# A change to a kernel

A Trainium2 kernel in raw Bass. Each change is traced through the code before it is run; then its result is given, and at the end why.

## The inputs

The reference program's inputs, by name, type and shape:

~~~text
x: float32 [6250, 256]
src: int32 [200000]
dst: int32 [200000]
edge_weight: float32 [200000]
L0_gnn_weight: float32 [256, 256]
L0_gnn_bias: float32 [256]
L0_mix_Wq: float32 [256, 256]
L0_mix_bq: float32 [256]
L0_mix_Wk: float32 [256, 256]
L0_mix_bk: float32 [256]
L0_mix_Wv: float32 [256, 256]
L0_mix_bv: float32 [256]
L0_mix_Wo: float32 [256, 256]
L0_mix_bo: float32 [256]
L0_mix_W1: float32 [256, 1024]
L0_mix_b1: float32 [1024]
L0_mix_W2: float32 [1024, 256]
L0_mix_b2: float32 [256]
L0_mix_ln1_g: float32 [256]
L0_mix_ln1_b: float32 [256]
L0_mix_ln2_g: float32 [256]
L0_mix_ln2_b: float32 [256]
L0_ffn_gamma: float32 [256]
L0_ffn_beta: float32 [256]
L0_ffn_Wr: float32 [256, 8]
L0_ffn_br: float32 [8]
L0_ffn_W1: float32 [8, 256, 512]
L0_ffn_b1: float32 [8, 512]
L0_ffn_W2: float32 [8, 512, 256]
L0_ffn_b2: float32 [8, 256]
~~~

## The kernel

This version passes the check below. Parts that the changes do not touch are left out, as marked.

~~~python
import concourse.bass as bass
from concourse import mybir
from contextlib import ExitStack
F32 = mybir.dt.float32
BF16 = mybir.dt.bfloat16
F16 = mybir.dt.float16
F32R = mybir.dt.float32r
I32 = mybir.dt.int32
U32 = mybir.dt.uint32
ALU = mybir.AluOpType
ACT = mybir.ActivationFunctionType
AX = mybir.AxisListType.X
ds = bass.ds
P = 128
N = 6250
NE = 200000
D = 256
# ... lines 18 to 26 left out
NB = -(-N // P)
LASTN = N - (NB - 1) * P
GB = 4
# ... lines 30 to 42 left out
RUN = 16
KP = 104
NF = 6
# ... lines 46 to 50 left out
ROOM = STREAMS * (RUN - 1)
GT = 2
GS = GT * P
HALF_G = 4
HT = HALF_G * GT
NG = (NE + NB * (ROOM + GS - 1)) // GS
WIN = 8
SLOTS = -(-NG // (2 * HALF_G)) * 2
NG = SLOTS * HALF_G
BODY = 2 * WIN
BODIES = SLOTS // BODY
REST = SLOTS - BODIES * BODY
assert BODIES == FULL + 1 and REST == 2
# ... lines 64 to 70 stand in the diff
ZW0 = NSLOT * RECW // (P * ZERO_DMAS)
DUMP = 2048
assert KP * RUN <= DUMP
TOPK = 2
CAP = NB * P + P
NTILE = (TOPK * NB * P + E * (P - 1)) // P
ZW = D + E + 4
TOK = D + E
# ... lines 79 to 82 left out
def wait(eng, sem, value, passed=None):
    eng.wait_ge(sem, value)
def wait_apart(eng, sem, value, passed):
    eng.wait_ge(sem, value)
    eng.sem_inc(passed, 1)
class Chain:
    def __init__(self, eng, sem, passed=None):
        self.eng, self.sem, self.base, self.off, self.k, self.passed = eng, sem, 0, 0, 0, passed
    def __call__(self, ins, apart=False):
        self.k += 1
        ins.then_inc(self.sem, 1)
        (wait_apart if apart else wait)(self.eng, self.sem, self.off + (self.base + self.k), self.passed)
# ... lines 95 to 112 left out
    body(0, GB, GB, False)
    over_turns(eng, chain, 1, FULL - 1, per, lambda i: body(i, GB, GB, True))
    body(FULL - 1, GB, 1, True)
    body(FULL, 1, 0, True)
    body(FULL + 1, 0, 0, False)
def over_bodies(eng, chain, per, body):
    body(0, 0, GB, GB, BODY)
    over_turns(eng, chain, 1, FULL - 1, per, lambda n: body(n, GB, GB, GB, BODY))
# ... lines 121 to 127 stand in the diff
            W1, b1, W2, b2, ln1_g, ln1_b, ln2_g, ln2_b, gamma, beta, Wr, br, eW1, eb1, eW2, eb2, out):
    support = nc.dram_tensor("support", (NB * P, D), F32).ap()
    slots = nc.dram_tensor("slots", (NSLOT + STREAMS * DUMP, RECW), BF16).ap()
    xnb = nc.dram_tensor("xnb", (NB * P, D), F32).ap()
    resid = nc.dram_tensor("resid", (NB * P, D), F32).ap()
    agg = nc.dram_tensor("agg", (NB * P, D), F32).ap()
    routed = nc.dram_tensor("routed", (E * CAP + P, ZW), F32).ap()
    total = nc.dram_tensor("total", (CAP, D), F32).ap()
    ctx = ExitStack()
    with ctx:
        def sem(name):
            return ctx.enter_context(nc.semaphore(name))
        def alloc(stack, name, shape, dt=F32):
            return stack.enter_context(nc.sbuf_tensor(name, shape, dt))
        ident = alloc(ctx, "ident", [P, P])
        iota_row = alloc(ctx, "iota_row", [P, P])
        ones = alloc(ctx, "ones", [P, P])
        eps_col = alloc(ctx, "eps_col", [P, 1])
        ps = [ctx.enter_context(nc.psum_tensor(f"ps{i}", [P, 512], F32)) for i in range(8)]
        early = ExitStack()
# ... lines 148 to 157 left out
        blockones = alloc(early, "blockones", [P, P])
        mv = alloc(early, "mv", [P, NB, 2])
        rstd = alloc(early, "rstd", [P, NB])
        kvbd = alloc(early, "kvbd", [P, KC, P])
        ksum = alloc(early, "ksum", [P, KC])
        ksel = alloc(early, "ksel", [P, KC, P])
        stats = alloc(early, "stats", [P, GB, 6])
        gmv = alloc(early, "gmv", [P, GB, 2])
# ... lines 166 to 173 stand in the diff
        iota_b = alloc(sorting, "iota_b", [P, NB, CH], BF16)
        iota_k = alloc(sorting, "iota_k", [P, KP, CH], BF16)
        iota_r = alloc(sorting, "iota_r", [P, RUN, CH], BF16)
        before = alloc(sorting, "before", [P, JT, JT, CH], BF16)
        fresh = alloc(sorting, "fresh", [P, CH, NB + 1])
        k16 = alloc(sorting, "k16", [P, 2])
        zeros = alloc(sorting, "zeros", [P, ZW0], BF16)
        bkt = alloc(sorting, "bkt", [P, ECP], BF16)
# ... lines 182 to 197 left out
        gcount = alloc(sorting, "gcount", [P, NB])
# ... lines 199 to 209 left out
        low_b = alloc(sorting, "low_b", [P, BATCH], BF16)
        high_b = alloc(sorting, "high_b", [P, BATCH], BF16)
        xin = alloc(sorting, "xin", [P, GB, D])
        xn1 = alloc(sorting, "xn1", [P, GB, D])
        xnT1 = alloc(sorting, "xnT1", [P, KC, GB * P])
        kraw = alloc(sorting, "kraw", [P, 2, D])
        kneg = alloc(sorting, "kneg", [P, 2, D])
        kphi = alloc(sorting, "kphi", [P, 2, D])
# ... lines 218 to 224 stand in the diff
        t_low = [alloc(early, f"t_low{a}", [P, WT]) for a in range(2)]
# ... lines 226 to 232 stand in the diff
        xb2 = alloc(early, "xb2", [P, GB, D])
        xnT = alloc(early, "xnT", [P, KC, GB * P])
        qneg = alloc(early, "qneg", [P, KC, GB * P])
        qphi = alloc(early, "qphi", [P, KC, GB * P])
        attnT = alloc(early, "attnT", [P, KC, GB * P])
# ... lines 238 to 250 stand in the diff
        fore = ExitStack()
        work = alloc(fore, "work", [P, 4, GB * D])
        fore.close()
        h_pre = [alloc(late, f"h_pre{q}", [P, H])[:, :] for q in range(2)]
        h_act = [alloc(late, f"h_act{q}", [P, H])[:, :] for q in range(2)]
        h_s = [[alloc(late, f"h_s{n}{q}", [P, H], F32R)[:, :] for q in range(2)] for n in range(2)]
        zT = alloc(late, "zT", [P, KC, GB * P])
        zx = [alloc(late, f"zx{r}", [P, GB, ZW]) for r in range(2)]
# ... lines 259 to 323 left out
        gspan_done = sem("gspan_done")
        gcol_done = sem("gcol_done")
# ... lines 326 to 345 left out
        kvbd_done = sem("kvbd_done")
        iota_done = sem("iota_done")
        flags_done = sem("flags_done")
        flags_summed = sem("flags_summed")
        dest_done = sem("dest_done")
        xa_in = sem("xa_in")
        xf_in = sem("xf_in")
        conv_done = sem("conv_done")
# ... lines 354 to 360 stand in the diff
        tr2_done = sem("tr2_done")
        trc2_done = sem("trc2_done")
        q_done = sem("q_done")
        qneg_done = sem("qneg_done")
        qexp_done = sem("qexp_done")
        qphi_done = sem("qphi_done")
        att_done = sem("att_done")
        attn_done = sem("attn_done")
# ... lines 369 to 431 left out
        def _(sp):
# ... lines 433 to 438 left out
            def load_x(to, g, nb, done):
                if nb == GB:
                    sp.dma_start(to[:, :, :], x[ds(g * (GB * P), GB * P), :].rearrange("(t p) d -> p t d", p=P)).then_inc(done, 16)
# ... lines 442 to 464 left out
            def load_slots(w, a, groups):
                sp.dma_start(raws[a][:, 0:groups, :, :].rearrange("p g t c -> p g (t c)"),
                             table[:, ds(w * (WIN * HALF_G), groups), :]).then_inc(raw_in[a], 16)
            load_slots(0, 0, WIN * HALF_G)
            load_x(xa, 0, GB, xa_in)
            load_slots(1, 1, WIN * HALF_G)
# ... lines 471 to 473 left out
            def body(n, prev, cur, nxt, count):
# ... lines 475 to 477 left out
                if cur:
                    sp.wait_ge(conv_done, n * 2 + 1)
                    load_slots(n * 2 + 2, 0, WIN * HALF_G if nxt else REST * HALF_G)
                if prev:
                    sp.wait_ge(mix_done, n)
                    sp.dma_start(resid[ds(n * (GB * P) - GB * P, prev * P), :].rearrange("(t p) d -> p t d", p=P),
# ... lines 484 to 486 left out
                if nxt:
                    sp.wait_ge(conv_done, n * 2 + 2)
                    load_slots(n * 2 + 3, 1, WIN * HALF_G)
                    sp.wait_ge(xnb_ready, n + 2)
                    sp.dma_start(xnb[ds(n * (GB * P) + GB * P, nxt * P), :].rearrange("(t p) d -> p t d", p=P),
                                 xb2[:, 0:nxt, :]).then_inc(xnb_stored, 16)
            over_bodies(sp, None, 0, body)
            def stage_expert(e):
                for n, (a, chunks) in enumerate(((eW1, KC), (eW2, HC))):
                    sp.dma_start(stage[:, 2 * (e % 2) + n, :].rearrange("p (c n) -> p c n", c=chunks),
                                 a[e, :, :].rearrange("(c p) n -> p c n", p=P)).then_inc(stage_in[e % 2], 16)
# ... lines 498 to 504 stand in the diff
            FIRST = 2 * GB
            def store_sums(k, lo, hi):
                sp.dma_start(agg[lo * P:hi * P, :].rearrange("(t p) d -> p t d", p=P), R[:, lo:hi, :]).then_inc(agg_stored[k], 16)
            store_sums(0, GB, FIRST)
            for n, a in enumerate((gamma, beta)):
                sp.dma_start(lrow_b[:, n, :], a.partition_broadcast(P)).then_inc(late_in, 16)
            sp.dma_start(br_b[:, :], br.partition_broadcast(P)).then_inc(late_in, 16)
            sp.dma_start(router_f[:, :, :], Wr.rearrange("(c p) n -> p c n", p=P)).then_inc(late_in, 16)
# ... lines 513 to 548 left out
            def load_tile(i, s):
                row = sp.value_load(row_i[0:1, ds(i, 1)], min_val=0, max_val=E * CAP)
                sp.dma_start(zt[s][:, :], routed[ds(row, P), :]).then_inc(zt_in[s], 16)
# ... lines 552 to 564 left out
        def _(pool):
            seq = Chain(pool, pool_seq)
            pool.memset(zeros[:, :], 0.0).then_inc(z_ready, 1)
            pool.memset(ones_bf[:, :], 1.0)
            seq(pool.memset(ones[:, :], 1.0))
            pool.affine_select(out=tri_bf[:, :], in_=ones_bf[:, :], compare_op=ALU.is_gt, fill=0.0, base=0,
                               pattern=[[1, P]], channel_multiplier=-1)
            pool.iota(iota_row[:, :], [[1, P]], base=0, channel_multiplier=0, allow_small_or_imprecise_dtypes=True)
            pool.iota(k16[:, 1:2], [[0, 1]], base=0, channel_multiplier=RUN, allow_small_or_imprecise_dtypes=True)
# ... lines 574 to 579 stand in the diff
            pool.iota(iota_r[:, :, :], [[1, RUN], [0, CH]], base=0, channel_multiplier=0, allow_small_or_imprecise_dtypes=True)
            pool.memset(before[:, :, :, :], 0.0)
            seq(pool.memset(fresh[:, :, :], 1.0))
            for j in range(1, JT):
                pool.memset(before[:, j, 0:j, :], 1.0)
            pool.memset(fresh[:, :, 0:1], 0.0)
            pool.memset(nrun[:, :, 0:1], 0)
            for s in range(STREAMS):
                for c in range(s, CH + STREAMS, STREAMS):
                    pool.memset(runs[:, c, NB:NB + 1], float(NSLOT + s * DUMP))
# ... lines 590 to 592 left out
            seq(pool.affine_select(out=bv3, in_=ones[:, :].rearrange("p (h d) -> p h d", d=DH), compare_op=ALU.is_ge,
                                   fill=0.0, base=0, pattern=[[-DH, P // DH], [0, DH]], channel_multiplier=1))
            pool.affine_select(out=bv3, in_=bv3, compare_op=ALU.is_ge, fill=0.0, base=DH - 1,
# ... lines 596 to 616 left out
            pool.iota(iota_g, [[1, NG]], base=0, channel_multiplier=0, allow_small_or_imprecise_dtypes=True).then_inc(iota_done, 1)
            def body(n, prev, cur, nxt, count):
                for s in range(count):
                    a, h = s // WIN % 2, s % 2
                    if s % WIN == 0:
                        wait_apart(pool, conv_done, n * 2 + (s // WIN + 1), pool_passed)
                    if s >= 2 or not (isinstance(n, int) and n == 0):
                        wait_apart(pool, summed, n * (BODY * HALF_G) + (s - 1) * HALF_G, pool_passed)
                    for j in range(HT):
                        col = (s % WIN) * HT + j
                        pool.indirect_dma_start(
                            out=rows[h][:, j, :], out_offset=None, in_=support,
# ... lines 629 to 635 stand in the diff
            pool.affine_select(out=tri_l[:, :], in_=ones[:, :], compare_op=ALU.is_gt, fill=0.0, base=0,
                               pattern=[[1, P]], channel_multiplier=-1)
            pool.iota(empty[:, TOK:TOK + 1].bitcast(I32), [[0, 1]], base=NB * P, channel_multiplier=1)
            pool.iota(tok_all[:, :], [[P, NB]], base=0, channel_multiplier=1)
            pool.iota(part_col[:, :], [[0, 1]], base=0, channel_multiplier=1, allow_small_or_imprecise_dtypes=True)
            seq(pool.iota(first_row[:, :], [[CAP, E]], base=0, channel_multiplier=0, allow_small_or_imprecise_dtypes=True))
            pool.sem_inc(const_l, 1)
            pool.dma_start(routed[E * CAP:E * CAP + P, :], empty[:, :]).then_inc(empty_in, 16)
# ... lines 644 to 671 left out
        def _(pe):
# ... lines 673 to 677 left out
                return onehot[k][:, j, :, :].rearrange("p b c -> p (b c)")
            def add_counts(i):
                for k in range(2):
                    pe.wait_ge(oh_done, i * 2 + (k + 1))
                    for j in range(JT):
                        last = pe.matmul(counts, lhsT=ones_bf[:, :], rhs=flat(k, j), start=False, stop=False, skip_group_check=True)
                    last.then_inc(oh_read, 1)
            over_turns(pe, None, 0, PAIRS, 0, add_counts)
# ... lines 686 to 694 stand in the diff
                    for j in range(nb):
                        last = pe.transpose(ps[banks[c]][:, j * P:(j + 1) * P], source[:, j, c * P:(c + 1) * P], ident[:, :])
                last.then_inc(done, 1)
            def ranks(q, k):
                pe.wait_ge(oh_done, q + (NQ + 1))
                if not (isinstance(q, int) and q == 0):
                    pe.wait_ge(t1v_done, q)
                for j in range(JT):
# ... lines 703 to 706 left out
            def sort(q, k):
                pe.wait_ge(op_done, q + 1)
                for c in range(CH):
                    half, o = c // (CH // 2), c % (CH // 2) * (RUN * NF)
                    if o == 0 and not (isinstance(q, int) and q == 0):
                        pe.wait_ge(rec_done, q * 2 + (half - 1))
                    for j in range(JT):
                        last = pe.matmul(ps[2 + half][0:KP, o:o + RUN * NF], lhsT=piece[:, j, :, c], rhs=spread[:, j, :, :, c],
# ... lines 715 to 758 left out
                    products(i, 3)
                    accumulate(i, 2, nb)
                if nxt:
                    turn(i + 1, nxt)
                sort(i * 2 + 1, 1)
            pe.wait_ge(mixw_in, 16 * MIXW_DMAS)
            ranks(0, 0)
            turn(0, GB)
# ... lines 767 to 776 stand in the diff
                h = s % 2
                first_one = isinstance(n, int) and n == 0
                pe.wait_ge(hot_done, n * BODY + (s + 1))
                pe.wait_ge(gathered[h], n * (BODY // 2 * 16 * HT) + (s // 2 + 1) * (16 * HT))
                for q in range(HALF_G):
                    if s or not first_one:
                        pe.wait_ge(carried, n * (BODY * HALF_G) + (s - 1) * HALF_G + (q + 1))
                    for t in range(GT):
# ... lines 785 to 823 left out
            def contracted(n, j, nb):
                if j == 0:
                    pe.wait_ge(relu_done, n * FC + FC)
                for f in range(FC):
                    last = pe.matmul(ps[6 + j // 2][:, (j % 2) * D:(j % 2 + 1) * D], lhsT=uT[:, f, j * P:(j + 1) * P],
# ... lines 829 to 831 left out
            def body(n, prev, cur, nxt, count):
                for s in range(count):
                    sum_half(n, s)
                    if cur:
# ... lines 836 to 841 left out
                        if s == 8:
                            pe.wait_ge(h1_done, n + 1)
                            transposes(cur, h1, (6, 7), trh_done)
# ... lines 845 to 858 left out
            def turned(g, nb):
                pe.wait_ge(z_done, g + 1)
                for c in range(KC):
                    for j in range(nb):
                        last = pe.transpose(ps[c][:, j * P:(j + 1) * P], zx[g % 4][:, j, c * P:(c + 1) * P], ident[:, :])
# ... lines 864 to 870 left out
            def ranked(g, nb):
# ... lines 872 to 874 left out
                pe.matmul(ps[3][:, GB * E:(GB + nb) * E], lhsT=ones[:, :], rhs=row, start=True, stop=True).then_inc(rank_done, 1)
# ... lines 876 to 882 left out
            def tz(turns, i, s):
# ... lines 884 to 886 left out
                for c in range(KC):
                    last = pe.transpose(ps[7 * q][:, c * P:(c + 1) * P], zt[s][:, c * P:(c + 1) * P], ident[:, :])
                last.then_inc(tz_done, 1)
            def up(i, s):
                q = s % 2
                e = pe.value_load(expert_i[0:1, ds(i, 1)], min_val=0, max_val=E - 1)
                pe.wait_ge(tlo_done, i + (1 + SLACK))
                pe.wait_ge(b1_done, i + (SLACK - 1))
                for c in range(KC):
                    last = split_product(ps[1 + q][:, :], lambda n: z_s[n][q][:, c, :],
                                         lambda n: w_all[:, ds(e, 1), n, 0, c * H:(c + 1) * H].rearrange("p e n -> p (e n)"),
                                         c == 0, c == KC - 1)
                last.then_inc(up_done, 1)
            def th(i, s):
# ... lines 901 to 903 left out
                for f in range(HC):
                    last = pe.transpose(ps[3 + q][:, f * P:(f + 1) * P], h_act[q][:, f * P:(f + 1) * P], ident[:, :])
                last.then_inc(th_done, 1)
            def down(i, s):
                q = s % 2
                e = pe.value_load(expert_i[0:1, ds(i, 1)], min_val=0, max_val=E - 1)
                pe.wait_ge(hlo_done, i + (1 + SLACK))
                pe.wait_ge(y_done, i + (SLACK - 1))
                for f in range(HC):
                    last = split_product(ps[5 + q][:, 0:D], lambda n: h_s[n][q][:, f * P:(f + 1) * P],
                                         lambda n: w_all[:, ds(e, 1), n, 1, f * D:(f + 1) * D].rearrange("p e n -> p (e n)"),
# ... lines 915 to 934 left out
        def _(act):
# ... lines 936 to 939 left out
            def copy_transposed(n, nb, banks, wait, to, done):
                T = nb * P
                act.wait_ge(wait, n + 1)
                for c in range(KC):
                    last = act.activation(to[:, c, 0:T], ps[banks[c]][:, 0:T], ACT.Copy)
                last.then_inc(done, 1)
            def pack(q, k):
                for half in range(2):
                    act.wait_ge(sorted_, q * 2 + (half + 1))
                    if half == 0 and not (isinstance(q, int) and q < 2):
                        for s in range(STREAMS):
                            act.wait_ge(scattered[s], q * (16 * CH // STREAMS) - 16 * CH // STREAMS)
                    act.activation(rec[k][0:KP, half * (CH // 2):(half + 1) * (CH // 2), :, 0:NF],
                                   ps[2 + half][0:KP, 0:CH // 2 * RUN * NF].rearrange("p (c r f) -> p c r f", r=RUN, f=NF),
                                   ACT.Copy).then_inc(rec_done, 1)
# ... lines 955 to 957 left out
            def take(i, j, nb):
# ... lines 959 to 961 left out
                act.activation(sup_sb[:, j, :], ps[7][:, 0:D], ACT.Copy).then_inc(sup_read, 1)
                if j == nb - 1:
                    act.wait_ge(sup_read, i * GB + nb)
                    act.dma_start(support[ds(i * (GB * P), nb * P), :].rearrange("(t p) d -> p t d", p=P),
# ... lines 966 to 982 left out
                if nb > 1:
                    take(i, 3, nb)
                    keys(i, 3)
                if nxt:
                    copy_transposed(i + 1, nxt, (4, 7), tr_done, xnT1, trc_done)
                    take(i + 1, 0, nxt)
            deviate(0, GB)
            copy_transposed(0, GB, (4, 7), tr_done, xnT1, trc_done)
# ... lines 991 to 1010 stand in the diff
                    if cur and s == 1:
                        for hh in range(KC):
                            act.wait_ge(qneg_done, n * KC + (hh + 1))
                            act.activation(qneg[:, hh, 0:cur * P], qneg[:, hh, 0:cur * P], ACT.Exp).then_inc(qexp_done, 1)
                    if cur and s == 6:
                        act.wait_ge(var1_done, n + 1)
                        act.activation(grs[:, 0:cur], gmv[:, 0:cur, 1], ACT.Sqrt, bias=eps_col[:, 0:1]).then_inc(std1_done, 1)
                    if cur and s == 8:
                        copy_transposed(n, cur, (6, 7), trh_done, hT, trhc_done)
                    if cur and 9 <= s < 12:
                        for f in ((0, 1, 2), (3, 4, 5), (6, 7))[s - 9]:
                            act.wait_ge(ff1_done, n * FC + (f + 1))
                            act.activation(uT[:, f, 0:cur * P], ps[4 + f % 2][:, 0:cur * P], ACT.Relu,
# ... lines 1024 to 1028 left out
            def high_parts(e):
                for n in range(2):
                    act.activation(w_all[:, e, 0, n, :], stage[:, 2 * (e % 2) + n, :], ACT.Copy).then_inc(whi_done, 1)
            def turned(g, nb):
                T = nb * P
                act.wait_ge(zt_done, g + 1)
                for c in range(KC):
                    last = act.activation(zT[:, c, 0:T], ps[c][:, 0:T], ACT.Copy)
# ... lines 1037 to 1055 left out
            def z_high(i, s):
# ... lines 1057 to 1059 left out
                act.activation(z_s[0][q][:, :, :].rearrange("p c t -> p (c t)"), ps[7 * q][:, 0:D], ACT.Copy).then_inc(thi_done, 1)
            def h_high(i, s):
# ... lines 1062 to 1064 left out
                act.activation(h_s[0][q], ps[3 + q][:, :], ACT.Copy).then_inc(hhi_done, 1)
# ... lines 1066 to 1085 left out
        def _(dve):
# ... lines 1087 to 1098 left out
            def flag(q, k, n):
                if not (isinstance(n, int) and n < 2):
                    dve.wait_ge(oh_read, n - 1)
                dve.tensor_tensor(out=onehot[k][:, :, :, :],
                                  in0=bkt[:, ds(q * BATCH, BATCH)].rearrange("p (j c) -> p j c", c=CH)[:, :, None, :].to_broadcast([P, JT, NB, CH]),
                                  in1=iota_b[:, None, :, :].to_broadcast([P, JT, NB, CH]), op=ALU.is_equal).then_inc(oh_done, 1)
# ... lines 1105 to 1113 left out
            seq(dve.tensor_tensor(out=ec[:, :], in0=ec[:, :], in1=fields[:, 3, :], op=ALU.subtract))
            seq(dve.tensor_copy(out=fields[:, 4, :], in_=ec[:, :]))
            seq(dve.tensor_tensor(out=fields[:, 5, :], in0=ec[:, :], in1=fields[:, 4, :], op=ALU.subtract))
            dve.wait_ge(tot_done, 1)
            seq(dve.tensor_reduce(out=tot[:, :, :], in_=ps[7][:, 0:NB * CH].rearrange("p (b i s) -> p s b i", i=CH // STREAMS, s=STREAMS),
                                  axis=AX, op=ALU.add))
            seq(dve.tensor_tensor(out=gcount[:, :], in0=tot[:, 0, :], in1=tot[:, 1, :], op=ALU.add))
            seq(dve.tensor_scalar(out=gint[:, :], in0=gcount[:, :], scalar1=float(ROOM + GS - 1), scalar2=None, op0=ALU.add))
            seq(dve.tensor_scalar(out=gint[:, :], in0=gint[:, :], scalar1=GS.bit_length() - 1, scalar2=None, op0=ALU.logical_shift_right))
# ... lines 1123 to 1136 stand in the diff
                cnt = ps[0][:, 0:NB * CH].rearrange("p (b c) -> p c b", c=CH)
                dve.wait_ge(oh_read, q + (NQ + 1))
                seq(dve.tensor_scalar(out=nrun[:, :, 1:NB + 1], in0=cnt, scalar1=float(RUN - 1), scalar2=None, op0=ALU.add))
                seq(dve.tensor_scalar(out=nrun[:, :, 1:NB + 1], in0=nrun[:, :, 1:NB + 1], scalar1=RUN.bit_length() - 1,
                                      scalar2=None, op0=ALU.logical_shift_right), apart=True)
                dve.tensor_tensor_scan(out=first[:, :, :].rearrange("p c b -> p (c b)"),
                                       data0=fresh[:, :, :].rearrange("p c b -> p (c b)"),
                                       data1=nrun[:, :, :].rearrange("p c b -> p (c b)"), initial=0.0, op0=ALU.mult, op1=ALU.add)
# ... lines 1145 to 1147 left out
                dve.scalar_tensor_tensor(out=rank[:, :, :], in0=first[:, :, 0:NB].rearrange("p c b -> p b c"), scalar=float(RUN),
                                         in1=ps[1][:, 0:NB * CH].rearrange("p (b c) -> p b c", c=CH),
                                         op0=ALU.mult, op1=ALU.add).then_inc(t1v_done, 1)
                seq(dve.scalar_tensor_tensor(out=shift[:, :, :], in0=first[:, :, :], scalar=-float(RUN), in1=runs[:, 0:CH, :],
                                             op0=ALU.mult, op1=ALU.add))
                dve.tensor_copy(out=runs[:, 0:STREAMS, 0:NB], in_=runs[:, CH:CH + STREAMS, 0:NB])
                seq(dve.scalar_tensor_tensor(out=reach[:, :, :], in0=first[:, :, :], scalar=k16[:, 0:1], in1=shift[:, :, :],
                                             op0=ALU.is_le, op1=ALU.mult))
# ... lines 1156 to 1161 left out
            def position(q, k):
                b3 = bkt[:, ds(q * BATCH, BATCH)].rearrange("p (j c) -> p j c", c=CH)
                dve.tensor_tensor(out=same[:, :, :, :], in0=b3[:, :, None, :].to_broadcast([P, JT, JT, CH]),
                                  in1=b3[:, None, :, :].to_broadcast([P, JT, JT, CH]), op=ALU.is_equal)
                dve.wait_ge(t1v_done, q + 1)
                seq(dve.tensor_tensor(out=marks[:, :, 0:NB, :], in0=onehot[k][:, :, :, :],
                                      in1=rank[:, None, :, :].to_broadcast([P, JT, NB, CH]), op=ALU.mult))
                seq(dve.tensor_tensor(out=marks[:, :, NB:MROWS, :], in0=same[:, :, :, :], in1=before[:, :, :, :], op=ALU.mult))
# ... lines 1170 to 1175 left out
                dve.tensor_tensor(out=high_b[:, :], in0=pos_i[:, :], in1=low_i[:, :], op=ALU.subtract)
                seq(dve.tensor_copy(out=low_b[:, :], in_=low_i[:, :]))
            def spread_out(q, k):
# ... lines 1179 to 1181 left out
                seq(dve.tensor_tensor(out=place[:, :, :, :], in0=low3.to_broadcast([P, JT, RUN, CH]),
                                      in1=iota_r[:, None, :, :].to_broadcast([P, JT, RUN, CH]), op=ALU.is_equal))
                dve.tensor_tensor(out=piece[:, :, :, :], in0=high3.to_broadcast([P, JT, KP, CH]),
                                  in1=iota_k[:, None, :, :].to_broadcast([P, JT, KP, CH]), op=ALU.is_equal)
                for f in range(NF):
                    value = fields[:, f, ds(q * BATCH, BATCH)].rearrange("p (j c) -> p j c", c=CH)[:, :, None, :]
                    last = dve.tensor_tensor(out=spread[:, :, :, f, :], in0=place[:, :, :, :],
                                             in1=value.to_broadcast([P, JT, RUN, CH]), op=ALU.mult)
                last.then_inc(op_done, 1)
            def moments(source, nb, m, done):
                for j in range(nb):
                    last = dve.bn_stats(out=stats[:, j, :], in_=source[:, j, :])
                seq(last, apart=True)
# ... lines 1195 to 1197 left out
            def normalise(i, nb):
                dve.wait_ge(std_done, i + 1)
                seq(dve.reciprocal(out=frs[:, 0:nb], in_=frs[:, 0:nb]))
                dve.tensor_copy(out=mv[:, ds(i * GB, nb), :], in_=fmv[:, 0:nb, :])
                dve.tensor_copy(out=rstd[:, ds(i * GB, nb)], in_=frs[:, 0:nb])
                if not (isinstance(i, int) and i == 0):
                    dve.wait_ge(tr_done, i)
                for j in range(nb):
                    last = dve.tensor_scalar(out=xn1[:, j, :], in0=xin[:, j, :], scalar1=fmv[:, j, 0:1], scalar2=frs[:, j:j + 1],
                                             op0=ALU.subtract, op1=ALU.mult)
# ... lines 1208 to 1257 left out
            for c in range(KC):
                o = c * (P + 4)
                dve.tensor_tensor(out=kvbd[:, c, :], in0=ps[5][:, o:o + P], in1=blockones[:, :], op=ALU.mult)
                seq(dve.tensor_copy(out=ksum[:, c:c + 1], in_=ps[5][:, o + P:o + P + 1]))
            for c in range(KC):
                last = dve.tensor_scalar(out=ksel[:, c, :], in0=blockones[:, :], scalar1=ksum[:, c:c + 1], scalar2=None, op0=ALU.mult)
# ... lines 1264 to 1266 left out
            def convert(w, a, groups):
# ... lines 1268 to 1276 left out
                seq(dve.scalar_tensor_tensor(out=t_dst[a][:, 0:n], in0=flat[:, :, 0], scalar=float(P), in1=flat[:, :, 1],
                                             op0=ALU.mult, op1=ALU.add))
                dve.sem_inc(conv_done, 1)
            def select(n, s, first_one):
                a, h = s // WIN % 2, s % 2
                if not first_one:
                    dve.wait_ge(summed, n * (BODY * HALF_G) + (s - 1) * HALF_G)
                for k in range(HT):
                    col = s % WIN * HT + k
                    last = dve.tensor_scalar(out=hot[h][:, k, :], in0=iota_row[:, :], scalar1=t_low[a][:, col:col + 1],
                                             scalar2=t_w[a][:, col:col + 1], op0=ALU.is_equal, op1=ALU.mult)
                last.then_inc(hot_done, 1)
# ... lines 1289 to 1303 stand in the diff
                    b = n * GB + j
                    last = dve.tensor_scalar(out=xn[:, j, :], in0=xa[:, j, :], scalar1=mv[:, ds(b, 1), 0:1].rearrange("p a d -> p (a d)"),
                                             scalar2=rstd[:, ds(b, 1)], op0=ALU.subtract, op1=ALU.mult)
                last.then_inc(xn2_done, 1)
                dve.wait_ge(xn2_done, n + 1)
                if not (isinstance(n, int) and n == 0):
                    dve.wait_ge(xnb_stored, n * 16)
                dve.tensor_tensor(out=xb2[:, 0:nb, :], in0=xn[:, 0:nb, :], in1=wide(6, nb), op=ALU.add).then_inc(xnb_ready, 1)
# ... lines 1312 to 1324 left out
            def weigh_heads(n, nb, step):
# ... lines 1326 to 1332 left out
                else:
                    seq(dve.reciprocal(out=attnT[:, 1, 0:T], in_=attnT[:, 1, 0:T]))
                    for hh in range(KC):
                        last = dve.tensor_tensor(out=attnT[:, hh, 0:T], in0=ps[6 + hh][:, 0:T], in1=attnT[:, hh, 0:T], op=ALU.mult)
# ... lines 1337 to 1343 left out
            def layer_norm(n, nb, t, m, r, std_ready, rows_gb, to):
                dve.wait_ge(std_ready, n + 1)
                seq(dve.reciprocal(out=r[:, 0:nb], in_=r[:, 0:nb]))
                for j in range(nb):
                    last = dve.scalar_tensor_tensor(out=t[:, j, :], in0=t[:, j, :], scalar=m[:, j, 0:1], in1=row_b[:, rows_gb[0], :],
                                                    op0=ALU.subtract, op1=ALU.mult)
                seq(last)
                for j in range(nb):
                    last = dve.scalar_tensor_tensor(out=to[:, j, :], in0=t[:, j, :], scalar=r[:, j:j + 1], in1=row_b[:, rows_gb[1], :],
                                                    op0=ALU.mult, op1=ALU.add)
                return last
            def body(n, prev, cur, nxt, count):
                for s in range(count):
# ... lines 1357 to 1375 left out
                    if cur and s == 5:
                        seq(dve.tensor_tensor(out=xn[:, 0:cur, :], in0=xn[:, 0:cur, :], in1=wide(0, cur), op=ALU.add))
                        if nxt:
                            convert(n * 2 + 1, 1, WIN * HALF_G)
                        else:
                            convert(n * 2 + 1, 1, WIN * HALF_G)
# ... lines 1382 to 1385 left out
                    if cur and s == 7:
                        layer_norm(n, cur, tmp, gmv, grs, std1_done, (2, 3), h1).then_inc(h1_done, 1)
                        dve.wait_ge(h1_done, n + 1)
                        dve.tensor_tensor(out=h1b[:, 0:cur, :], in0=h1[:, 0:cur, :], in1=wide(1, cur), op=ALU.add)
                    if cur and s == 12:
                        convert(n * 2 + 2, 0, WIN * HALF_G if nxt else REST * HALF_G)
                    if nxt and s == 14:
                        widen(n + 1, nxt)
            for s in range(STREAMS):
                dve.wait_ge(scattered[s], SCAT_ALL)
            dve.wait_ge(sup_stored, STORES)
            dve.wait_ge(kvbd_done, 1)
# ... lines 1398 to 1417 stand in the diff
                for n in range(2):
                    dve.wait_ge(whi_done, 2 * e + n + 1)
                    dve.tensor_tensor(out=w_all[:, e, 1, n, :], in0=stage[:, 2 * (e % 2) + n, :],
                                      in1=w_all[:, e, 0, n, :].bitcast(F32), op=ALU.subtract).then_inc(wlo_done, 1)
            for s in (tlo_done, b1_done, gelu_done, hlo_done, y_done, up_done, th_done, down_done):
                dve.sem_inc(s, SLACK)
            def read(g, nb):
                k = g % 2
# ... lines 1426 to 1432 left out
                seq(last, apart=True)
# ... lines 1434 to 1436 left out
                dve.tensor_scalar(out=lrs[:, 0:nb], in0=lmv[:, 0:nb, 1], scalar1=1.0 + EPS, scalar2=EPS * EPS,
                                  op0=ALU.mult, op1=ALU.add).then_inc(var_t, 1)
            def norm(g, nb):
# ... lines 1440 to 1444 left out
                for j in range(nb):
                    last = dve.scalar_tensor_tensor(out=z[:, j, 0:D], in0=y[k][:, j, :], scalar=lmv[:, j, 0:1],
                                                    in1=lrow_b[:, 0, :], op0=ALU.subtract, op1=ALU.mult)
                seq(last)
                for j in range(nb):
                    last = dve.scalar_tensor_tensor(out=z[:, j, 0:D], in0=z[:, j, 0:D], scalar=lrs[:, j:j + 1],
                                                    in1=lrow_b[:, 1, :], op0=ALU.mult, op1=ALU.add)
                last.then_inc(z_done, 1)
            def choose(n, nb):
                dve.wait_ge(logit_done, n + 1)
                seq(dve.tensor_tensor(out=logit[:, 0:nb, :], in0=ps[2][:, 0:nb * E].rearrange("p (t e) -> p t e", e=E),
                                      in1=br_b[:, None, :].to_broadcast([P, nb, E]), op=ALU.add), apart=True)
                for j in range(nb):
                    last = dve.max(out=top[:, j, :], in_=logit[:, j, :])
                seq(last, apart=True)
# ... lines 1460 to 1462 left out
                dve.tensor_tensor(out=gw[:, 0:nb, 0], in0=top[:, 0:nb, 1], in1=top[:, 0:nb, 0], op=ALU.subtract).then_inc(gap_done, 1)
                seq(dve.tensor_copy(out=topf[:, 0:nb, :], in_=topi[:, 0:nb, 0:TOPK]))
                for m in range(TOPK):
                    last = dve.tensor_tensor(out=chosen[:, m, 0:nb, :], in0=iota_row[:, None, 0:E].to_broadcast([P, nb, E]),
                                             in1=topf[:, 0:nb, m:m + 1].to_broadcast([P, nb, E]), op=ALU.is_equal)
# ... lines 1468 to 1470 left out
            def settle(n, nb):
# ... lines 1472 to 1475 left out
                seq(dve.tensor_tensor(out=gw[:, 0:nb, 3], in0=gw[:, 0:nb, 1], in1=gw[:, 0:nb, 2], op=ALU.mult))
                for m in range(TOPK):
                    last = dve.tensor_tensor(out=share[:, m, 0:nb, :], in0=chosen[:, m, 0:nb, :],
                                             in1=gw[:, 0:nb, 2 + m:3 + m].to_broadcast([P, nb, E]), op=ALU.mult)
                seq(last)
                dve.tensor_tensor(out=z[:, 0:nb, D:D + E], in0=share[:, 0, 0:nb, :], in1=share[:, 1, 0:nb, :], op=ALU.add)
                dve.tensor_copy(out=z[:, 0:nb, TOK].bitcast(I32), in_=tok_all[:, ds(n * GB, nb)])
# ... lines 1483 to 1488 left out
                for m in range(TOPK):
                    last = dve.tensor_tensor(out=pick[:, m, 0:nb, :], in0=chosen[:, m, 0:nb, :], in1=rowpos[:, 0:nb, :], op=ALU.mult)
# ... lines 1491 to 1517 left out
            seq(dve.tensor_tensor(out=tiles_f[:, :], in0=run[:, 0, :], in1=first_row[:, :], op=ALU.subtract))
            seq(dve.tensor_scalar(out=tiles_i[:, :], in0=tiles_f[:, :], scalar1=float(P - 1), scalar2=None, op0=ALU.add))
            seq(dve.tensor_scalar(out=tiles_i[:, :], in0=tiles_i[:, :], scalar1=P.bit_length() - 1, scalar2=None, op0=ALU.logical_shift_right))
            seq(dve.tensor_copy(out=tiles_f[:, :], in_=tiles_i[:, :]))
            seq(dve.tensor_tensor_scan(out=ends[:, :], data0=ones[:, 0:E], data1=tiles_f[:, :], initial=0.0, op0=ALU.mult, op1=ALU.add))
            seq(dve.tensor_tensor(out=past[:, :, :], in0=iota_row[:, 0:NTILE, None].to_broadcast([P, NTILE, E]),
                                  in1=ends[:, None, :].to_broadcast([P, NTILE, E]), op=ALU.is_ge))
            seq(dve.tensor_reduce(out=tile_e[:, :], in_=past[:, :, :], axis=mybir.AxisListType.X, op=ALU.add))
            seq(dve.tensor_tensor(out=past[:, :, :], in0=past[:, :, :], in1=tiles_f[:, None, :].to_broadcast([P, NTILE, E]), op=ALU.mult))
            seq(dve.tensor_reduce(out=tile_s[:, :], in_=past[:, :, :], axis=mybir.AxisListType.X, op=ALU.add))
            seq(dve.tensor_tensor(out=tile_s[:, :], in0=iota_row[:, 0:NTILE], in1=tile_s[:, :], op=ALU.subtract))
            seq(dve.tensor_scalar(out=tile_r[:, :], in0=tile_e[:, :], scalar1=float(CAP), scalar2=None, op0=ALU.mult))
            seq(dve.scalar_tensor_tensor(out=tile_r[:, :], in0=tile_s[:, :], scalar=float(P), in1=tile_r[:, :], op0=ALU.mult, op1=ALU.add))
            dve.tensor_scalar(out=row_i[:, :], in0=tile_r[:, :], scalar1=float(E * CAP), scalar2=None, op0=ALU.min)
            dve.tensor_scalar(out=expert_i[:, :], in0=tile_e[:, :], scalar1=float(E - 1), scalar2=None, op0=ALU.min).then_inc(map_done, 1)
            dve.wait_ge(map_done, 1)
            def z_low(i, s, added):
# ... lines 1535 to 1539 left out
                dve.tensor_tensor(out=z_s[1][q][:, :, :].rearrange("p c t -> p (c t)"), in0=ps[7 * q][:, 0:D],
                                  in1=z_s[0][q][:, :, :].rearrange("p c t -> p (c t)").bitcast(F32), op=ALU.subtract).then_inc(tlo_done, 1)
            def h_low(i, s):
                q = s % 2
                dve.wait_ge(hhi_done, i + 1)
                dve.tensor_tensor(out=h_s[1][q], in0=ps[3 + q][:, :], in1=h_s[0][q].bitcast(F32), op=ALU.subtract).then_inc(hlo_done, 1)
            def bias(i, s):
                q = s % 2
                e = dve.value_load(expert_i[0:1, ds(i, 1)], min_val=0, max_val=E - 1)
                dve.wait_ge(up_done, i + (1 + SLACK))
                dve.wait_ge(gelu_done, i + (SLACK - 1))
                dve.tensor_tensor(out=h_pre[q], in0=ps[1 + q][:, :], in1=b1_b[:, ds(e, 1), :].rearrange("p e n -> p (e n)"),
                                  op=ALU.add).then_inc(b1_done, 1)
                return e
            def weigh(i, s, e, added):
# ... lines 1555 to 1558 left out
                seq(dve.tensor_tensor(out=y_w[q], in0=ps[5 + q][:, 0:D], in1=b2_b[:, ds(e, 1), :].rearrange("p e n -> p (e n)"), op=ALU.add))
                dve.tensor_scalar(out=y_w[q], in0=y_w[q], scalar1=side[s][:, ds(e, 1)], scalar2=None, op0=ALU.mult).then_inc(y_done, 1)
# ... lines 1561 to 1575 left out
            with dve.Fori(1, TILE_STEPS) as it:
                seq.off, seq.k = it * RING - RING, 0
                e = dve.value_load(expert_i[0:1, ds(it * RING, 1)], min_val=0, max_val=E - 1)
# ... lines 1579 to 1581 left out
            e = dve.value_load(expert_i[0:1, TILE_STEPS * RING:TILE_STEPS * RING + 1], min_val=0, max_val=E - 1)
# ... lines 1583 to 1603 left out
~~~

## The check

Each version is built for the chip and then run in the instruction-level simulator with its race detector on. The run must end, and the outputs must be finite and agree with the reference within bounds. A version can fail by a data race, a semaphore race, a deadlock, NaN or inf, wrong values, a read of memory that it has not written, or a refusal by the build. The simulator fills memory that was never written with NaN and refuses most reads of bytes that still belong to an earlier tile. The race detector takes semaphore waits and drains, with what follows from them, as order. Queue order serves between TensorE's matmuls and transposes, except in the row-tile case below; on another engine it does not order a compute instruction's write after an earlier compute instruction's read, whatever the distance. It also counts as data races, when nothing orders them, two engines on one PSUM bank and 32-partition quadrant, reads included; two matmuls from different row tiles of one tiling mode into one bank and quadrant; and two Pool instructions in which different Q7 cores both read or both write the same 16 partitions, the cores being counted from each operand's start partition. A wait on an engine's compute instruction covers its earlier compute instructions. Most reads of SBUF or PSUM bytes last written under another tensor's name are refused, padding included.

## Change 1, to the kernel above

~~~diff
--- before.py
+++ after.py
@@ -64,7 +64,6 @@
 WT = WIN * HT
 NWIN = 2 * BODIES + 1
 NSLOT = NG * GS
-CARRY = 2 * HALF_G
 assert NG // 2 <= 512
 ZERO_DMAS = 16
 assert NSLOT * RECW % (P * ZERO_DMAS) == 0
@@ -121,7 +120,6 @@
     body(FULL - 1, GB, GB, 1, BODY)
     body(FULL, GB, 1, 0, BODY)
     body(FULL + 1, 1, 0, 0, REST)
-KEPT_CREDIT = 1
 SORT_SEQ = 42
 BODY_SEQ = 16
 def program(nc, x, src, dst, edge_weight, gnn_w, gnn_b, Wq, bq, Wk, bk, Wv, bv, Wo, bo,
@@ -166,8 +164,8 @@
         grs = alloc(early, "grs", [P, GB])
         fmv = alloc(early, "fmv", [P, GB, 2])
         frs = alloc(early, "frs", [P, GB])
-        gspan = alloc(early, "gspan", [P, 3, NB])
-        gcol = alloc(early, "gcol", [P, 4])
+        gspan = alloc(early, "gspan", [P, 2, NB])
+        gcol = alloc(early, "gcol", [P, 1])
         sorting = ExitStack()
         tri_bf = alloc(sorting, "tri_bf", [P, P], BF16)
         ones_bf = alloc(sorting, "ones_bf", [P, P], BF16)
@@ -218,7 +216,6 @@
         vaug = alloc(sorting, "vaug", [P, 2, KC, P + 4])
         sup_sb = alloc(sorting, "sup_sb", [P, GB, D])
         sorting.close()
-        keep = alloc(early, "keep", [P, NG])
         dest_i = alloc(early, "dest_i", [P, NG], I32)
         raws = [alloc(early, f"raws{a}", [P, WIN * HALF_G, GT, RECW], BF16) for a in range(2)]
         t_dst = [alloc(early, f"t_dst{a}", [P, WT], I32) for a in range(2)]
@@ -226,7 +223,6 @@
         t_w = [alloc(early, f"t_w{a}", [P, WT]) for a in range(2)]
         rows = [alloc(early, f"rows{h}", [P, HT, D]) for h in range(2)]
         hot = [alloc(early, f"hot{h}", [P, HT, P]) for h in range(2)]
-        carry = alloc(early, "carry", [P, CARRY, D])
         xa = alloc(early, "xa", [P, GB, D])
         xf = alloc(early, "xf", [P, GB, D])
         xn = alloc(early, "xn", [P, GB, D])
@@ -238,13 +234,13 @@
         tmp = alloc(early, "tmp", [P, GB, D])
         fin = alloc(early, "fin", [P, GB, D])
         h1 = alloc(early, "h1", [P, GB, D])
-        dest_f = h1[:, :, :].rearrange("p t d -> p (t d)")[:, 0:NG]
         hT = alloc(early, "hT", [P, KC, GB * P])
         h1b = alloc(early, "h1b", [P, GB, D])
         mixed = alloc(early, "mixed", [P, GB, D])
         uT = alloc(early, "uT", [P, FC, GB * P])
         iota_g = uT[:, 0:2, :].rearrange("p a n -> p (a n)")[:, 0:NG]
-        gflags = uT[:, 2:8, :].rearrange("p a n -> p (a n)")[:, 0:3 * NG].rearrange("p (k g) -> p k g", k=3)
+        gflags = uT[:, 2:4, :].rearrange("p a n -> p (a n)")[:, 0:NG]
+        apart = alloc(early, "apart", [P, P])
         R = alloc(early, "R", [P, NB + 1, D])
         early.close()
         late = ExitStack()
@@ -354,7 +350,6 @@
         hot_done = sem("hot_done")
         summed = sem("summed")
         carried = sem("carried")
-        sum_kept = sem("sum_kept")
         xn2_done = sem("xn2_done")
         xnb_ready = sem("xnb_ready")
         xnb_stored = sem("xnb_stored")
@@ -498,7 +493,6 @@
             sp.wait_ge(xnb_stored, STORES)
             sp.wait_ge(resid_stored, STORES)
             sp.wait_ge(carried, NG)
-            sp.wait_ge(sum_kept, NG + KEPT_CREDIT)
             for to, a in ((xb, xnb), (y[0], resid)):
                 sp.dma_start(to, a[0:GB * P, :].rearrange("(t p) d -> p t d", p=P)).then_inc(group_in[0], 16)
             sp.dma_start(ag, R[:, 0:GB, :]).then_inc(group_in[0], 16)
@@ -574,6 +568,7 @@
             pool.iota(k16[:, 0:1], [[0, 1]], base=0, channel_multiplier=1, allow_small_or_imprecise_dtypes=True)
             pool.iota(iota_b[:, :, :], [[1, NB], [0, CH]], base=0, channel_multiplier=0,
                       allow_small_or_imprecise_dtypes=True).then_inc(consts, 1)
+            pool.memset(R[:, :, :], 0.0)
             pool.affine_select(out=ident[:, :], in_=ones[:, :], compare_op=ALU.is_equal, fill=0.0, base=0,
                                pattern=[[-1, P]], channel_multiplier=1)
             pool.iota(iota_k[:, :, :], [[RUN, KP], [0, CH]], base=0, channel_multiplier=0, allow_small_or_imprecise_dtypes=True)
@@ -629,7 +624,6 @@
                             in_offset=bass.IndirectOffsetOnAxis(ap=t_dst[a][:, col:col + 1], axis=0)).then_inc(gathered[h], 16)
             over_bodies(pool, None, 0, body)
             pool.wait_ge(carried, NG)
-            pool.wait_ge(sum_kept, NG + KEPT_CREDIT)
             pool.wait_ge(xnb_stored, STORES)
             pool.wait_ge(resid_stored, STORES)
             seq(pool.memset(empty[:, :], 0.0))
@@ -686,9 +680,7 @@
             pe.matmul(counts, lhsT=zeros[:, 0:P], rhs=zeros[:, 0:NB * CH], start=False, stop=True).then_inc(tot_done, 1)
             pe.wait_ge(consts, 2)
             pe.wait_ge(gspan_done, 1)
-            for k in range(3):
-                last = pe.matmul(ps[6][0:NB, k:k + 1], lhsT=gspan[:, k, :], rhs=ident[:, 0:1], start=True, stop=True)
-            last.then_inc(gcol_done, 1)
+            pe.matmul(ps[6][0:NB, 0:1], lhsT=gspan[:, 0, :], rhs=ident[:, 0:1], start=True, stop=True).then_inc(gcol_done, 1)
             pe.matmul(ps[5][:, 0:2 * (P + 4)], lhsT=zeros[:, 0:P], rhs=zeros[:, 0:2 * (P + 4)], start=True, stop=False)
             def transposes(nb, source, banks, done):
                 for c in range(KC):
@@ -767,10 +759,9 @@
             over_sort(pe, None, 0, pair)
             pe.matmul(ps[5][:, 0:2 * (P + 4)], lhsT=zeros[:, 0:P], rhs=zeros[:, 0:2 * (P + 4)], start=False, stop=True).then_inc(kvacc_done, 1)
             pe.wait_ge(flags_done, 1)
-            for k in range(3):
-                for half in range(2):
-                    last = pe.matmul(ps[2 * k + half][:, 0:NG // 2], lhsT=ones[0:NB, :],
-                                     rhs=gflags[0:NB, k, half * (NG // 2):(half + 1) * (NG // 2)], start=True, stop=True)
+            for half in range(2):
+                last = pe.matmul(ps[half][:, 0:NG // 2], lhsT=ones[0:NB, :],
+                                 rhs=gflags[0:NB, half * (NG // 2):(half + 1) * (NG // 2)], start=True, stop=True)
             last.then_inc(flags_summed, 1)
             pe.wait_ge(dest_done, 1)
             def sum_half(n, s):
@@ -991,20 +982,8 @@
             take(0, 0, GB)
             over_sort(act, None, 0, pair)
             pack(NQ - 1, 1)
-            act.wait_ge(dest_done, 1)
-            act.sem_inc(sum_kept, KEPT_CREDIT)
-            def keep_sums(n, s):
-                for q in range(HALF_G):
-                    c = s % 2 * HALF_G + q
-                    g = n * (BODY * HALF_G) + (s * HALF_G + q)
-                    where = act.value_load(dest_i[0:1, ds(g, 1)], min_val=0, max_val=NB)
-                    act.wait_ge(sum_kept, g + KEPT_CREDIT)
-                    act.wait_ge(carried, g + 1)
-                    act.activation(R[:, ds(where, 1), :].rearrange("p a d -> p (a d)"), carry[:, c, :],
-                                   ACT.Copy).then_inc(sum_kept, 1)
             def body(n, prev, cur, nxt, count):
                 for s in range(count):
-                    keep_sums(n, s)
                     if prev and s == 0:
                         act.wait_ge(var2_done, n)
                         act.activation(frs[:, 0:prev], fmv[:, 0:prev, 1], ACT.Sqrt, bias=eps_col[:, 0:1]).then_inc(std2_done, 1)
@@ -1123,14 +1102,14 @@
             seq(dve.tensor_copy(out=gcount[:, :], in_=gint[:, :]))
             seq(dve.tensor_tensor_scan(out=gspan[:, 0, :], data0=ones[:, 0:NB], data1=gcount[:, :], initial=0.0,
                                        op0=ALU.mult, op1=ALU.add))
-            seq(dve.tensor_tensor(out=gspan[:, 1, :], in0=gspan[:, 0, :], in1=gcount[:, :], op=ALU.subtract))
-            dve.tensor_scalar(out=gspan[:, 2, :], in0=gspan[:, 0, :], scalar1=-1.0, scalar2=None, op0=ALU.add).then_inc(gspan_done, 1)
+            dve.tensor_tensor(out=gspan[:, 1, :], in0=gspan[:, 0, :], in1=gcount[:, :], op=ALU.subtract).then_inc(gspan_done, 1)
+            dve.wait_ge(gspan_done, 1)
             dve.wait_ge(consts, 2)
             seq(dve.tensor_scalar(out=runs[:, 0, 0:NB], in0=gspan[:, 1, :], scalar1=float(GS), scalar2=None, op0=ALU.mult))
             seq(dve.scalar_tensor_tensor(out=runs[:, 1, 0:NB], in0=tot[:, 0, :], scalar=float(RUN - 1), in1=runs[:, 0, 0:NB],
                                          op0=ALU.add, op1=ALU.add))
             dve.wait_ge(gcol_done, 1)
-            dve.tensor_copy(out=gcol[0:NB, 0:3], in_=ps[6][0:NB, 0:3])
+            dve.tensor_copy(out=gcol[0:NB, 0:1], in_=ps[6][0:NB, 0:1])
             def bcast3(a, shape):
                 return a.to_broadcast(shape)
             def locate(q, k):
@@ -1289,15 +1268,13 @@
             def carry_on(n, s):
                 first_one = isinstance(n, int) and n == 0
                 for q in range(HALF_G):
-                    c = s % 2 * HALF_G + q
                     g = n * (BODY * HALF_G) + (s * HALF_G + q)
+                    where = dve.value_load(dest_i[0:1, ds(g, 1)], min_val=0, max_val=NB)
+                    there = R[:, ds(where, 1), :].rearrange("p a d -> p (a d)")
+                    if q or s or not first_one:
+                        dve.wait_ge(carried, g)
                     dve.wait_ge(summed, g + 1)
-                    if s >= 2 or not first_one:
-                        dve.wait_ge(sum_kept, g + (1 - CARRY + KEPT_CREDIT))
-                    dve.scalar_tensor_tensor(out=carry[:, c, :], in0=carry[:, (c - 1) % CARRY, :],
-                                             scalar=keep[:, ds(g, 1)], in1=ps[q][:, 0:D],
-                                             op0=ALU.mult, op1=ALU.add).then_inc(carried, 1)
-                    dve.wait_ge(carried, g + 1)
+                    dve.tensor_tensor(out=there, in0=there, in1=ps[q][:, 0:D], op=ALU.add).then_inc(carried, 1)
             def widen(n, nb):
                 dve.wait_ge(xa_in, n * 16 + 16)
                 for j in range(nb):
@@ -1398,20 +1375,13 @@
             convert(0, 0, WIN * HALF_G)
             widen(0, GB)
             select(0, 0, True)
-            seq(dve.memset(carry[:, CARRY - 1, :], 0.0))
             dve.wait_ge(iota_done, 1)
-            for k in range(3):
-                last = dve.tensor_scalar(out=gflags[0:NB, k, :], in0=iota_g[0:NB, :], scalar1=gcol[0:NB, k:k + 1],
-                                         scalar2=None, op0=(ALU.is_ge, ALU.is_equal, ALU.is_equal)[k])
-            last.then_inc(flags_done, 1)
+            dve.tensor_scalar(out=gflags[0:NB, :], in0=iota_g[0:NB, :], scalar1=gcol[0:NB, 0:1],
+                              scalar2=None, op0=ALU.is_ge).then_inc(flags_done, 1)
             dve.wait_ge(flags_summed, 1)
             for half in range(2):
-                cols = slice(half * (NG // 2), (half + 1) * (NG // 2))
-                bucket, is_first, is_last = [ps[2 * k + half][:, 0:NG // 2] for k in (0, 1, 2)]
-                dve.tensor_scalar(out=keep[:, cols], in0=is_first, scalar1=-1.0, scalar2=1.0, op0=ALU.mult, op1=ALU.add)
-                seq(dve.tensor_scalar(out=dest_f[:, cols], in0=bucket, scalar1=-float(NB), scalar2=None, op0=ALU.add))
-                seq(dve.tensor_tensor(out=dest_f[:, cols], in0=dest_f[:, cols], in1=is_last, op=ALU.mult))
-            dve.tensor_scalar(out=dest_i[:, :], in0=dest_f[:, :], scalar1=float(NB), scalar2=None, op0=ALU.add).then_inc(dest_done, 1)
+                last = dve.tensor_copy(out=dest_i[:, half * (NG // 2):(half + 1) * (NG // 2)], in_=ps[half][:, 0:NG // 2])
+            last.then_inc(dest_done, 1)
             dve.wait_ge(dest_done, 1)
             over_bodies(dve, seq, BODY_SEQ, body)
             def low_weights(e):
~~~

### Trace

1. Hunks in order.
- `CARRY` and `KEPT_CREDIT` go.
- `gspan` shrinks to two planes and `gcol` to one column.
- `keep`, `carry`, `dest_f` and `sum_kept` go.
- `gflags` is one plane in `uT[:, 2:4, :]`.
- `apart` (512 bytes) is new, in front of `R`.
- SP and Pool lose their waits on `sum_kept`.
- Pool gains `pool.memset(R[:, :, :], 0.0)` in its constants.
- PE makes one `gcol` product into `ps[6]` and two flag products into `ps[0]` and `ps[1]`.
- ACT loses `keep_sums` and its wait on `dest_done`.
- DVE's `gspan_done` moves to plane 1, followed by a wait.
- `carry_on` adds `ps[q]` into `R` at a loaded index.
- The flag block copies `ps[half]` to `dest_i`.

2. Sizes. NB = 49. `runs` and `tot` show two streams, so ROOM = 30 and GS = 256. NG starts as (200000 + 49*285)//256 = 835, SLOTS = 105*2 = 210, and NG = 840. BODIES = 13, REST = 2, FULL = 12. NG//2 = 420 columns is 1680 bytes, inside one bank. `gflags` needs 840 of the 1024 floats in `uT[:, 2:4, :]`, and `iota_g` sits in `uT[:, 0:2, :]`, which is disjoint.

3. Are the destinations right? `gspan[:, 0, :]` is the inclusive scan. `gcol[b]` is the end of bucket b, and the flag is g >= end. Summing 49 rows of ones gives the number of buckets already ended. Group 0 gives 0; group end0 gives 1; groups past the last bucket give 49 = NB, the spare row of `R`. `min_val=0, max_val=NB` holds. The copy from fp32 PSUM to an I32 tile in SBUF is a legal operand pair, and the counts are small integers.

4. Are banks 0 and 1 free of two engines? DVE waits for `flags_summed` before reading. PE executes `pe.wait_ge(dest_done, 1)` before the first `sum_half`, and `dest_done` rides on the second copy. That line separates them. `dve.wait_ge(dest_done, 1)` also precedes DVE's own `value_load`.

5. Could `carry_on` race with itself? At g = 0 there is no earlier add. At g = 1 the wait is `carried` >= 1; at g = 64 (n = 1, s = 0, q = 0), `carried` >= 64; at g = 839, `carried` >= 839. Each read of `there` follows the full completion of the previous add, so the same row in adjacent groups is safe. `summed` >= g + 1 covers the product. PE reuses `ps[q]` after `carried` reaches (s-1)*4 + q + 1, exactly the add that read that bank. In-place addition with identical access patterns and one PSUM input is legal; the PSUM rule of the Trainium skill allows one PSUM tensor input for VectorE.

6. Do the removed waits leave something open? SP's and Pool's `sum_kept` waits protected ACT's writes to `R`, and ACT writes it no more; DVE's guarded the slots of `carry`, which is gone. SP and Pool still wait for `carried` >= NG = 840, which covers the last DVE add. `gspan_done` followed by its own wait makes plane 1 visible to `runs`. PE reads plane 0 after the same semaphore. The ACT writes in body 0 still follow `qneg_done` and similar waits. The `seq` calls removed are outside the turned bodies, so BODY_SEQ = 16 is not affected.

7. Who writes `R` before the first add? Only the Pool memset does, under the name `R`, near the kernel's start. DVE waits for `consts` 2 later. The second increment of `consts` stands in left-out lines, but `ident` is built after the memset and PE uses it after `consts` 2, which suggests coverage. The memset's position in time is new: earlier, `R` was written only after sorting.

8. Where does `R` lie? `sorting.close()` frees its bytes, and `dest_i` through `R` are allocated from that base. `R` also must keep zeros through the whole sort, so it must begin past the end of `sorting`. Bytes in front of it per partition:
- `dest_i` 3360
- `raws` about 2048 if RECW is 8
- `t_*` 1536
- `rows` 16384, `hot` 8192
- `xa`, `xf`, `xn`, `xb2` 16384
- `xnT`, `qneg`, `qphi`, `attnT` 16384
- six tiles from `tmp` to `mixed` 24576
- `uT` 16384 (FC = 8)
- `apart` 512

The total is 105760. Before the change it was about 116800, with `keep` (3360) and `carry` (8192) and without `apart`.

9. How long is `sorting`? FULL + 2 = 14 pairs give 28 batches over 1563 edge columns, hence BATCH = 56. KP = 104 fits JT = 7, CH = 8. The printed allocations, `tri_bf` to `sup_sb`, add to about 35484. The tensors whose lines are left out have shapes fixed by use:
- `fields` 6*1568*2 = 18816
- `onehot` 10976
- `marks` 6272
- `same` 784
- `place` 1792
- `piece` 56*104*2 = 11648
- `spread` 56*96*2 = 10752
- `rec` about 4096
- `first`, `nrun`, `shift`, `reach` about 6400
- `runs` 2000
- `rank` 784 or more
- small ones about 1000

The sum is about 110800, and `ec` adds 6272 unless it is a view. These declarations are not printed, so aliases among them cannot be excluded.

10. By that sum `sorting` ends at least 5 KB past the start of `R`. A larger RECW does not help, because `rec` and `zeros` grow faster than `raws`. The last tensor of `sorting` is `sup_sb`, 4096 bytes, which then covers the low rows of `R`. ACT writes it in every `take`, as `act.activation(sup_sb[:, j, :], ps[7][:, 0:D], ACT.Copy)`, well after Pool's memset. The first add has `where` = 0 and reads `R[:, 0, :]`, whose bytes were last written under the name of a sorting tensor. The check refuses that read. Had it gone through, the values would be wrong.

11. Could the overlap show as a race first? `xin` ends about 20.5 KB below the end of `sorting`, so SP's early load would meet the memset only if the region were larger than about 126 KB. `sup_sb` is written after products that need `ident`, which Pool makes after the memset, so that pair is probably ordered. `kphi` and `vaug` also lie near the end; their initial writes are left out.

12. Another consequence of the shift: `R` sits about 11 KB lower, while `late` tensors reuse the bytes of `early` as SP still reads `R`. Those allocations are left out, so nothing is claimed.

13. Weighing. The arithmetic of buckets, the semaphores and the banks closes. The riskiest new access is the read of `there` relying on zeros placed before the sort. `apart` of 512 bytes would suffice only if `sorting` ended within 105760 bytes, and the sum points above that, with uncertainty from unseen lines. The forecast is a refused read of bytes of another tensor, with a race as second possibility.

Verdict before the run: it reads memory that it has not written, or goes out of bounds (chance of passing: 42 in 100).

### Result

The version failed with a data race.

~~~text
RaceCondition: Single-core race (core 0)
WRITE(R) without proper synchronization with prior op WRITE(vaug) which is DVE instruction #5, but this WRITE is only synchronized with DVE instructions through #0.
Prior Instruction I-8279 : DVE Memset out=[dt.float32@vaug_set+128:[[528, 128], [132, 4]]] mode=Const constant=1065353216 
Current Instruction I-522 :  PL Memset out=[dt.float32@R_set:[[12800, 128], [1, 12800]]] mode=Const constant=0 
~~~

## Trying a fix

Step 10 found the overlap; the pair reported is step 11's `vaug`: I-522 (Pool) clears `R`, I-8279 (DVE instruction #5) sets `vaug`'s ones, and I-522 is ordered after DVE only through #0. `R` must be cleared after the sort, at its old offset, since step 12's `late` layout is unseen.

~~~diff
--- before.py
+++ after.py
@@ -241,5 +241,5 @@
         iota_g = uT[:, 0:2, :].rearrange("p a n -> p (a n)")[:, 0:NG]
         gflags = uT[:, 2:4, :].rearrange("p a n -> p (a n)")[:, 0:NG]
-        apart = alloc(early, "apart", [P, P])
+        apart = alloc(early, "apart", [P, 2936])
         R = alloc(early, "R", [P, NB + 1, D])
         early.close()
@@ -569,5 +569,4 @@
             pool.iota(iota_b[:, :, :], [[1, NB], [0, CH]], base=0, channel_multiplier=0,
                       allow_small_or_imprecise_dtypes=True).then_inc(consts, 1)
-            pool.memset(R[:, :, :], 0.0)
             pool.affine_select(out=ident[:, :], in_=ones[:, :], compare_op=ALU.is_equal, fill=0.0, base=0,
                                pattern=[[-1, P]], channel_multiplier=1)
@@ -1376,4 +1375,5 @@
             widen(0, GB)
             select(0, 0, True)
+            seq(dve.memset(R[:, :, :], 0.0))
             dve.wait_ge(iota_done, 1)
             dve.tensor_scalar(out=gflags[0:NB, :], in0=iota_g[0:NB, :], scalar1=gcol[0:NB, 0:1],
~~~

DVE clears `R` after its waits on `scattered`, `sup_stored` and `kvbd_done`, so the sort's accesses should be over, and `seq` orders the clear before the first add. The 11744 bytes of `apart` stand for `keep`, `carry` and the smaller `gspan`, so `R` lies within 16 bytes of its old place and no more room is needed. The remaining risk is the unseen waits around the tensors before `R`, which still lie lower than in the passing kernel. Chance of passing: 80 in 100.

The patched version passed the check.

The run confirms that the race is gone; the version was not run on a chip. The clear on DVE stands after the sort, so the patch cures the fault. It gives up the clear's overlap with the sort and, through the wider `apart`, the room that the removal of `keep` and `carry` had freed. Some of the waits around the tensors before `R` stand in left-out lines, so for them the argument rests on the run. "must be cleared after the sort" is too strong: an early clear also serves if `R` lies past the sorting tensors. No run tested the moved clear alone, so the need for the wider `apart` is not proven.

## Why change 1 failed

By the check's rule, two engines' writes to the same bytes need an order made by waits; `sorting.close()` makes none, and every wait printed before Pool's clear is on Pool's own `seq`. In the passing kernel ACT wrote `R` first, after `act.wait_ge(dest_done, 1)`.

A chip would be harmed: if Pool's clear lands last, it spoils ones of the sort. In any order, later `vaug` and `sup_sb` writes cover the first rows of `R`, onto which `carry_on` adds. Not run.

The trace in hindsight. Steps 8 to 10 found the overlap, but step 11 missed the race. It tested mainly `xin`, judged `sup_sb` probably ordered, and left `kphi` and `vaug` with "their initial writes are left out".

The trace's own totals reached further. 110804 - 105760 = 5044 bytes, and `sup_sb` takes 4096, so by these totals at least 948 bytes of `vaug` lie under `R`. The ones columns start 1600, 1072, 544 and 16 bytes before the end of `vaug`, so at least the last two are hit. Column P feeds `ksum` through `ps[5][:, o + P:o + P + 1]`, so some engine must fill it, and a fill by any engine, Pool included, races with the clear unless a wait or an explicit drain orders the two; the trace looked for no such wait.

Step 13 ranked the read of `R[:, 0, :]` first, though that read comes only after the whole sort. That second fault was not run alone. The patched version closes it too: `R` is cleared under its own name after the sort, before the first add.

To carry over. When an initialising write is moved ahead of a phase whose buffers were freed for reuse, add up both layouts, then hold that write against every engine's reads and writes of each overlapped tensor, the first writes included. Ask which wait orders each pair, and whether a later write of the phase destroys the initial values.
